# A change to a kernel

A Trainium2 kernel in raw Bass. Each change is traced through the code before it is run; then its result is given, and at the end why.

## The inputs

From the reference program:

~~~python
kernel_name = 'mk_flamingo_gated_d4_seqx_r8_a0c88b'
~~~

The reference program's inputs, by name, type and shape:

~~~text
x: float32 [8, 256, 128]
ctx_1024: float32 [8, 256, 128]
g_xattn: float32 [4]
g_ffn: float32 [4]
L0_xattn_random_features: float32 [8, 32]
L0_ffn_W_qkv: float32 [128, 384]
L0_ffn_b_qkv: float32 [384]
L0_ffn_W_gate: float32 [128, 8]
L0_ffn_b_gate: float32 [8]
L0_ffn_W_experts: float32 [8, 128, 128]
L0_ffn_b_experts: float32 [8, 128]
L1_xattn_Wq: float32 [128, 512]
L1_xattn_Wkv: float32 [128, 1024]
L1_xattn_Wout: float32 [512, 128]
L1_xattn_bout: float32 [128]
L1_ffn_w_router: float32 [128, 8]
L1_ffn_fc1_w: float32 [8, 128, 256]
L1_ffn_fc2_w: float32 [8, 128, 128]
L1_ffn_gate_w: float32 [128, 256]
L1_ffn_up_w: float32 [128, 256]
L1_ffn_down_w: float32 [256, 128]
L2_xattn_Wq: float32 [128, 128]
L2_xattn_bq: float32 [128]
L2_xattn_Wk: float32 [128, 128]
L2_xattn_bk: float32 [128]
L2_xattn_Wv: float32 [128, 128]
L2_xattn_bv: float32 [128]
L2_xattn_Wo: float32 [128, 128]
L2_xattn_bo: float32 [128]
L2_ffn_shared_w1: float32 [128, 512]
L2_ffn_shared_b1: float32 [512]
L2_ffn_shared_w2: float32 [512, 128]
L2_ffn_shared_b2: float32 [128]
L2_ffn_router_w: float32 [128, 8]
L2_ffn_router_b: float32 [8]
L2_ffn_exp_w1: float32 [8, 128, 512]
L2_ffn_exp_b1: float32 [8, 512]
L2_ffn_exp_w2: float32 [8, 512, 128]
L2_ffn_exp_b2: float32 [8, 128]
L3_xattn_Wq: float32 [128, 128]
L3_xattn_bq: float32 [128]
L3_xattn_Wk: float32 [128, 128]
L3_xattn_bk: float32 [128]
L3_xattn_Wv: float32 [128, 128]
L3_xattn_bv: float32 [128]
L3_xattn_Wo: float32 [128, 128]
L3_xattn_bo: float32 [128]
L3_ffn_sim_matrix: float32 [128, 16]
L3_ffn_gates: float32 [16]
L3_ffn_q_proj: float32 [16, 128, 128]
L3_ffn_k_proj: float32 [16, 128, 128]
L3_ffn_v_proj: float32 [16, 128, 128]
L3_ffn_o_proj: float32 [16, 128, 128]
~~~

## The kernel

This version passes the check below. Parts that the changes do not touch are left out, as marked.

~~~python
from contextlib import ExitStack
import numpy as np
import concourse.bass as bass
from concourse import mybir
F32, BF16 = mybir.dt.float32, mybir.dt.bfloat16
ACT = mybir.ActivationFunctionType
ALU = mybir.AluOpType
AX = mybir.AxisListType
NB, T, D = 8, 256, 128
P = 128
NT = T // P
H, HD = 16, 8
# ... lines 13 to 21 left out
RF_SCALE = float(D) ** -0.25
# ... lines 23 to 64 left out
        self.sem, self.total = sem, 0
# ... lines 66 to 69 left out
    def at(self, n):
        return self.counter.sem, self.base + n
    def one(self):
        return self.counter.sem, 1
# ... lines 74 to 93 left out
    def sb(self, name, shape, dtype=F32):
        if name not in self.bufs:
            self.bufs[name] = self.ctx.enter_context(self.nc.sbuf_tensor(name, shape, dtype))
        return self.bufs[name]
# ... lines 98 to 103 left out
        sem = self.ctx.enter_context(self.nc.semaphore(name))
        self.lasting = max(self.lasting, sem.num)
        return sem
    def sem(self, name, steps):
        if name not in self.sems:
            sem = self.block_ctx.enter_context(self.nc.semaphore(name))
            self.first = sem.num if self.first is None else min(self.first, sem.num)
            self.last = sem.num if self.last is None else max(self.last, sem.num)
            self.sems[name] = Counter(sem)
        return Signal(self.sems[name], steps)
# ... lines 114 to 127 left out
def split(k, pool, source, parts, done, first):
    k.nc.gpsimd.tensor_tensor(source, source, parts[:, 0, :], ALU.subtract).then_inc(*done.one())
# ... lines 130 to 132 left out
    k.nc.gpsimd.tensor_tensor(parts[:, 2, :], source, parts[:, 1, :], ALU.subtract).then_inc(*done.one())
# ... lines 134 to 165 left out
class Units:
# ... lines 167 to 172 left out
    def at(self, s, lag, r):
        u, rest = divmod(s - self.first - r, self.rounds)
        return u - lag if s >= self.first and rest == 0 and 0 <= u - lag < self.count else -1
    def close(self, s):
        return s - self.closing_from if s >= self.closing_from else -1
class TopSelect(Units):
    OPS = 4
    def top_buffers(self, k, buf, n, count, rounds):
        self.ring = 1 if self.banks[0] is self.banks[1] else 2
        self.work, self.rest = buf.work, k.sb("top_rest", [P, NT, T])
        self.lead, self.eight = k.sb("top_lead", [P, 2, NT, 8]), k.sb("top_eight", [P, NT, 8])
        self.top, self.rest_done = k.sem(n + "top", self.OPS * count * rounds), k.sem(n + "rest", count)
# ... lines 185 to 218 left out
    def exp_scores(self, act, u):
# ... lines 220 to 226 left out
        for j in range(NT):
            e = self.k.nc.scalar.activation(self.p[:, u % 2, j, :], self.banks[u % 2][:, j * T:(j + 1) * T], ACT.Exp,
                                            bias=self.nmax[:, u, j:j + 1])
        e.then_inc(*self.exp_done.one())
    def exp_rest(self, act, u):
# ... lines 232 to 236 left out
        for j in range(NT):
            e = self.k.nc.scalar.activation(self.rest[:, j, :], self.work[:, u % 2, j, :], ACT.Exp, bias=self.nmax[:, u, j:j + 1])
        e.then_inc(*self.rest_done.one())
    def keep_top(self, pool, u):
        pool.wait_ge(*self.rest_done.at(u + 1))
        v = self.p[:, u % 2, :, :]
        self.k.nc.gpsimd.tensor_tensor(v, v, self.rest[:, :, :], ALU.subtract).then_inc(*self.p_ready.one())
# ... lines 244 to 253 left out
    def copy_pT(self, act, u):
# ... lines 255 to 259 left out
        self.k.nc.scalar.activation(self.pT[:, u % 2, :, :], self.banks[2][:, :], ACT.Copy).then_inc(*self.pT_copied.one())
class LayerNorm:
    def __init__(self, k, side, tag, x, bank):
        self.k, self.x, self.bank = k, x, bank
# ... lines 264 to 299 stand in the diff
    RING = 4
    def __init__(self, k, side, x, ctxT, ctx_tok, banks, load, start=None):
        self.name = "performer"
        self.k, self.x, self.ctxT, self.ctx_tok, self.banks, self.load, self.start = k, x, ctxT, ctx_tok, banks, load, start
        self.ln = LayerNorm(k, side, "a", x, banks[0])
# ... lines 305 to 374 left out
            for j in range(NT):
                for g in range(NG):
                    self.k.turn(b[j][:, g * P:(g + 1) * P], self.oT[:, g, j * P:(j + 1) * P]).then_inc(*self.back.one())
# ... lines 378 to 384 stand in the diff
                                     scale=RF_SCALE).then_inc(*self.exp_ready.one())
        if s == 2:
            for half in range(2):
                act.wait_ge(*self.proj_ready.at(NG + 2 * half + 2))
                nc.scalar.activation(self.qf[:, 2 * half:2 * half + 2, :], b[half][:, :], ACT.Exp,
                                     scale=RF_SCALE).then_inc(*self.exp_ready.one())
# ... lines 391 to 397 left out
        if u >= 0:
# ... lines 399 to 401 left out
            nc.scalar.activation(self.a[u % 4], b[u % 2][:, 0:3 * P], ACT.Copy).then_inc(*self.a_copied.one())
        u = self.at(s, 3, 0)
        if u >= 0 and u % HG == HG - 1:
            g = u // HG
            act.wait_ge(*self.pv_done.at(2 * g + 2))
            nc.scalar.activation(self.oT[:, g, :], b[2][:, (g % 2) * T:(g % 2 + 1) * T], ACT.Copy).then_inc(*self.oT_copied.one())
    def act_q1(self, act, u):
# ... lines 409 to 412 left out
        self.k.nc.scalar.activation(self.q1[:, u % self.RING, :], self.qf[:, g, :], ACT.Identity, bias=w["group_eps"][:, a:a + 1],
                                    scale=w["group_rows"][:, a:a + 1]).then_inc(*self.q1_ready.one())
# ... lines 415 to 421 stand in the diff
            nc.gpsimd.tensor_copy(self.v[:, :, :, 0:HD],
                                  self.ctx_tok[:, :, :].rearrange("p j (h d) -> p j h d", d=HD)).then_inc(*self.v_ready.one())
        if s == 2:
            for half in range(2):
                pool.wait_ge(*self.exp_ready.at(half + 1))
                v = self.kf[:, 2 * half:2 * half + 2, :]
                nc.gpsimd.tensor_scalar(v, v, 1e-4, 1.0, ALU.add, ALU.mult).then_inc(*self.kf_ready.one())
        u = self.at(s, 2, 0)
        if u >= 0 and u % 2 == 1:
            pool.wait_ge(*self.a_copied.at(u + 1))
            v = self.a_pairs[u // 2 % 2]
            nc.gpsimd.tensor_tensor(v, v, self.k.w["tri"].unsqueeze(1).unsqueeze(1).broadcast_to([P, 2, 2, P]),
                                    ALU.mult).then_inc(*self.a_masked.one())
    def dve(self, dve, s):
        nc = self.k.nc
# ... lines 437 to 445 stand in the diff
            t = [self.banks[j][:, :].rearrange("p (h c) -> p h c", c=PAD) for j in range(NT)]
            self.chain.mark(*(v.tensor_scalar(self.den[:, j, :], t[j][:, :, HD], 1.0 / M_RF, None, ALU.mult) for j in range(NT)))
# ... lines 448 to 452 left out
            self.chain.mark(v.tensor_tensor(self.den[:, :, :], self.den[:, :, :], self.tiny[:, :, :], ALU.add))
# ... lines 454 to 463 left out
            self.chain.mark(v.scalar_tensor_tensor(out=self.x[:, :, :], in0=self.o[:, :, :], scalar=self.k.tg[:, 0:1],
                                                   in1=self.x[:, :, :], op0=ALU.mult, op1=ALU.add))
            yield
            self.chain.ready(dve)
class HeadsStart(Units):
    def __init__(self, k, side, layer, x, ctxT, banks, tops, before):
        self.name = f"start{layer}"
        self.k, self.x, self.ctxT, self.banks, self.layer, self.tops, self.before = k, x, ctxT, banks, layer, tops, before
        self.ln = LayerNorm(k, side, "d", x, banks[0])
# ... lines 473 to 480 left out
    def pe(self, pe, s):
        nc, w, b, L = self.k.nc, self.k.w, self.banks, self.layer
        if s == 0:
            self.before.wait_banks(pe)
# ... lines 485 to 495 left out
    def act(self, act, s):
        nc, w, b, L = self.k.nc, self.k.w, self.banks, self.layer
        if s == 0:
            act.wait_ge(*self.proj.at(1))
            nc.scalar.activation(self.k32, b[2][:, 0:T], ACT.Identity, bias=w[f"bk{L}"]).then_inc(*self.leading.one())
            nc.scalar.activation(self.k_parts[:, 0, :], b[2][:, 0:T], ACT.Identity, bias=w[f"bk{L}"]).then_inc(*self.proj_copied.one())
            act.wait_ge(*self.proj.at(2))
            nc.scalar.activation(self.tops.heads_v[:, :, :, 0:HD], b[3][:, 0:NT * D].rearrange("p (j h d) -> p j h d", j=NT, d=HD),
                                 ACT.Copy).then_inc(*self.proj_copied.one())
        if s == 1:
            self.ln.act(act)
        if s == 2:
            act.wait_ge(*self.proj.at(3))
            scaled = self.k.bq_scaled[f"bq{L}"][:, :]
            nc.scalar.activation(self.q32, b[1][:, 0:T], ACT.Identity, bias=scaled, scale=HD ** -0.5).then_inc(*self.leading.one())
            nc.scalar.activation(self.q_parts[:, 0, :], b[1][:, 0:T], ACT.Identity, bias=scaled,
                                 scale=HD ** -0.5).then_inc(*self.proj_copied.one())
            act.wait_ge(*self.proj_copied.at(3))
    def pool(self, pool, s):
        if s == 0:
            v = self.tops.heads_v
            self.k.nc.gpsimd.memset(v[:, :, :, HD:HD + 1], 1.0).then_inc(*self.padded.one())
            self.k.nc.gpsimd.memset(v[:, :, :, HD + 1:], 0.0).then_inc(*self.padded.one())
            self.ln.pool(pool)
            pool.wait_ge(*self.padded.at(2))
            pool.wait_ge(*self.leading.at(1))
            pool.wait_ge(*self.proj_copied.at(1))
            split(self.k, pool, self.k32, self.k_parts, self.split, 0)
        if s == 2:
            pool.wait_ge(*self.leading.at(2))
            pool.wait_ge(*self.proj_copied.at(3))
            split(self.k, pool, self.q32, self.q_parts, self.split, PARTS)
# ... lines 528 to 535 stand in the diff
        self.previous, self.start = previous, start
        self.k, self.banks, self.topk, self.tops, self.before = k, banks, topk, tops, before
        buf = TopSpace(k)
# ... lines 539 to 569 left out
    def copy_pT(self, act, u):
# ... lines 571 to 575 left out
        self.k.nc.scalar.activation(self.pT[u % 4], self.banks[2][:, :].rearrange("p (k t) -> p k t", k=NT),
                                    ACT.Copy).then_inc(*self.pT_copied.one())
# ... lines 578 to 594 left out
    def act(self, act, s):
# ... lines 596 to 612 left out
        if u >= 0 and u % HG == HG - 1:
            g = u // HG
            act.wait_ge(*self.pv_done.at(g + 1))
            if g == 0 and self.before is not None:
                act.wait_ge(*self.before.back.at(NT))
            self.k.nc.scalar.activation(self.oT[:, g, :], self.banks[3][:, (g % 2) * T:(g % 2 + 1) * T],
                                        ACT.Copy).then_inc(*self.oT_copied.one())
            if g == NG - 1:
                act.wait_ge(*self.oT_copied.at(NG))
    def pool(self, pool, s):
        u = self.at(s, 0, 0)
        if u >= 0:
            self.negative_max(pool, u)
        u = self.at(s, 1, 2)
        if u >= 0:
            self.keep_top(pool, u)
# ... lines 629 to 633 left out
class HeadsEnd(Units):
    def __init__(self, k, side, layer, x, bank, gate, tops=None, gated=None):
        self.name = f"end{layer}"
        self.tops, self.gated = tops, gated
        self.k, self.x, self.bank, self.layer, self.gate = k, x, bank, layer, gate
# ... lines 639 to 671 left out
    def act(self, act, s):
        if s == 2:
            act.wait_ge(*self.o_turned.at(1))
            self.k.nc.scalar.activation(self.otT[:, :], self.bank[:, 0:T], ACT.Copy).then_inc(*self.otT_ready.one())
    def pool(self, pool, s):
        pass
# ... lines 678 to 694 left out
class PlainHeads(Units):
    RING = 4
    def __init__(self, k, side, layer, x, ctxT, banks, tag, gate=None, router=None, before=None, start=None, gated=None):
# ... lines 698 to 700 left out
        self.before, self.start = before, start
        self.order = "kqv" if ctxT is None else "kvq"
        self.ln = LayerNorm(k, side, tag, x, banks[0])
# ... lines 704 to 758 left out
    def pe(self, pe, s):
# ... lines 760 to 762 left out
        if s == 0 and self.before is not None:
            self.before.wait_banks(pe)
# ... lines 765 to 834 left out
            nc.vector.tensor_tensor(self.o[:, j, :].rearrange("p (h d) -> p h d", d=HD), t[j][:, :, 0:HD],
                                    self.rden[:, j, :].unsqueeze(2).broadcast_to([P, H, HD]),
                                    ALU.mult).then_inc(*self.o_ready.one())
# ... lines 838 to 844 stand in the diff
                e = nc.scalar.activation(self.v[:, :, :, 0:HD], b[1][:, 0:NT * D].rearrange("p (j h d) -> p j h d", j=NT, d=HD),
                                         ACT.Copy)
            elif what == "k":
                bias = self.k.w[f"bk{L}"]
                nc.scalar.activation(self.k32, b[2][:, 0:T], ACT.Identity, bias=bias).then_inc(*self.leading.one())
                e = nc.scalar.activation(self.stack.k_parts[:, 0, :], b[2][:, 0:T], ACT.Identity, bias=bias)
            else:
                bias = self.k.bq_scaled[f"bq{L}"][:, :]
                nc.scalar.activation(self.q32, b[3][:, 0:T], ACT.Identity, bias=bias, scale=HD ** -0.5).then_inc(*self.leading.one())
                e = nc.scalar.activation(self.stack.q_parts[:, 0, :], b[3][:, 0:T], ACT.Identity, bias=bias, scale=HD ** -0.5)
# ... lines 855 to 867 left out
        if u >= 0:
# ... lines 869 to 871 left out
            for j in range(NT):
                e = nc.scalar.activation(self.p[:, u % 2, j, :], b[u % 2][:, j * T:(j + 1) * T], ACT.Exp,
                                         bias=self.nmax[:, u, j:j + 1])
            e.then_inc(*self.exp_done.one())
        u = self.at(s, 2, 0)
        if u >= 0:
# ... lines 878 to 880 left out
            nc.scalar.activation(self.pT[u % 4], b[2][:, :].rearrange("p (k t) -> p k t", k=NT), ACT.Copy).then_inc(*self.pT_copied.one())
        u = self.at(s, 3, 0)
        if u >= 0 and u % HG == HG - 1:
            g = u // HG
            act.wait_ge(*self.pv_done.at(g + 1))
            nc.scalar.activation(self.oT[:, g, :], b[3][:, (g % 2) * T:(g % 2 + 1) * T], ACT.Copy).then_inc(*self.oT_copied.one())
        if self.close(s) == 3:
            act.wait_ge(*self.o_turned.at(1))
            nc.scalar.activation(self.otT[:, :], b[2][:, 0:T], ACT.Copy).then_inc(*self.otT_ready.one())
    def load_stack(self, act, u):
        if u >= self.RING:
            act.wait_ge(*self.scores.at(u - self.RING + 1))
# ... lines 893 to 899 stand in the diff
                pool.wait_ge(*self.leading.at(first + 1))
                pool.wait_ge(*self.proj_copied.at(number + 1))
                split(self.k, pool, (self.k32, self.q32)[first], (self.stack.k_parts, self.stack.q_parts)[first], self.split, PARTS * first)
    def dve(self, dve, s):
        nc = self.k.nc
# ... lines 905 to 913 stand in the diff
            yield from self.rt.dve_choose(dve)
        u = self.at(s, 1, 0)
# ... lines 916 to 920 left out
        if c == 2:
            yield from self.dve_normalise(dve)
        if c == 5:
            dve.wait_ge(*self.out_ps.at(1))
            self.chain.mark(nc.vector.scalar_tensor_tensor(
                out=self.x[:, :, :], in0=self.banks[3][:, 0:NT * D].rearrange("p (j d) -> p j d", j=NT),
                scalar=self.k.tg[:, self.gate:self.gate + 1], in1=self.x[:, :, :], op0=ALU.mult, op1=ALU.add))
            yield
            self.chain.ready(dve)
class WideStart(Units):
    def __init__(self, k, side, x, ctxT, banks, tops, before, weights=None, wide=None):
        self.name = "start1"
        self.wide = wide
        self.k, self.x, self.ctxT, self.banks, self.tops, self.before, self.weights = k, x, ctxT, banks, tops, before, weights
        self.ln = LayerNorm(k, side, "d", x, banks[0])
# ... lines 936 to 940 left out
    def pe(self, pe, s):
        nc, w, b = self.k.nc, self.k.w, self.banks
        if s == 0:
            if self.weights is not None:
                pe.wait_ge(self.weights, 16)
            self.before.wait_banks(pe)
# ... lines 947 to 961 left out
    def act(self, act, s):
        nc, b = self.k.nc, self.banks
        if s == 0:
            if self.wide is not None:
                act.wait_ge(*self.wide.pv_done.at(H1))
            for half in range(2):
                act.wait_ge(*self.proj.at(2 * half + 2))
                nc.scalar.activation(self.tops.kT[:, 2 * half:2 * half + 2, :], b[2 + half][:, :],
                                     ACT.Copy).then_inc(*self.proj_copied.one())
        if s == 1:
            for j in range(NT):
                act.wait_ge(*self.proj.at(4 + j + 1))
                nc.scalar.activation(self.tops.wide_v[:, j, :, 0:HD1], b[2 + j][:, :].rearrange("p (h d) -> p h d", d=HD1),
                                     ACT.Copy).then_inc(*self.proj_copied.one())
            self.ln.act(act)
        if s == 2:
            for half in range(2):
                act.wait_ge(*self.proj.at(6 + 2 * half + 2))
                nc.scalar.activation(self.tops.qT[:, 2 * half:2 * half + 2, :], b[1 + half][:, :], ACT.Copy,
                                     scale=HD1 ** -0.5).then_inc(*self.proj_copied.one())
            act.wait_ge(*self.proj_copied.at(6))
    def pool(self, pool, s):
        if s == 0:
            if self.wide is not None:
                pool.wait_ge(*self.wide.pv_done.at(H1))
            self.k.nc.gpsimd.memset(self.tops.wide_v[:, :, :, HD1:], 1.0).then_inc(*self.padded.one())
            self.ln.pool(pool)
            pool.wait_ge(*self.padded.at(1))
# ... lines 990 to 997 stand in the diff
        self.name = "wide"
        self.previous, self.start = previous, start
        self.k, self.banks, self.tops, self.before = k, banks, tops, before
# ... lines 1001 to 1046 left out
    def act(self, act, s):
        u = self.at(s, 1, 1)
        if u >= 0:
            self.exp_rest(act, u)
        u = self.at(s, 0, 1)
        if u >= 0:
            self.exp_scores(act, u)
        u = self.at(s, 1, 4)
        if u >= 0:
            self.copy_pT(act, u)
        u = self.at(s, 2, 0)
        if u >= 0:
            act.wait_ge(*self.rden_ready.at(u + 1))
            if u == 0 and self.before is not None:
                act.wait_ge(*self.before.back.at(NT))
            for j in range(NT):
                e = self.k.nc.scalar.activation(self.o[:, j, u * HD1:(u + 1) * HD1],
                                                self.banks[3][:, j * (HD1 + 1):j * (HD1 + 1) + HD1],
                                                ACT.Copy, scale=self.rden[:, u, j:j + 1])
            e.then_inc(*self.o_ready.one())
            if u == H1 - 1:
                act.wait_ge(*self.o_ready.at(H1))
    def pool(self, pool, s):
        u = self.at(s, 0, 0)
        if u >= 0:
            self.negative_max(pool, u)
        u = self.at(s, 1, 2)
        if u >= 0:
            self.keep_top(pool, u)
# ... lines 1076 to 1085 left out
class WideEnd(Units):
# ... lines 1087 to 1112 left out
    def act(self, act, s):
        if s == 0:
            for j in range(NT):
                act.wait_ge(*self.back.at(j + 1))
                self.k.nc.scalar.activation(self.otT[:, j, :, :], self.banks[j][:, :], ACT.Copy).then_inc(*self.otT_ready.one())
    def pool(self, pool, s):
        pass
# ... lines 1120 to 1127 left out
class WideEndInOneBank(Units):
    def __init__(self, k, side, x, bank, gate, rest, tops=None, mix=None):
        self.name = "end1"
        self.tops, self.mix = tops, mix
        self.k, self.x, self.bank, self.gate = k, x, bank, gate
# ... lines 1133 to 1158 left out
    def act(self, act, s):
        if s < NT:
            act.wait_ge(*self.back.at(s + 1))
            self.k.nc.scalar.activation(self.otT[:, s, :, :], self.bank[:, :], ACT.Copy).then_inc(*self.otT_ready.one())
    def pool(self, pool, s):
        pass
# ... lines 1165 to 1172 left out
class Router:
    def __init__(self, k, side, tag, kind, lhsT, weight, bias, bank, t_bank=None):
        self.k, self.kind, self.lhsT, self.weight, self.bias, self.bank, self.t_bank = k, kind, lhsT, weight, bias, bank, t_bank
# ... lines 1176 to 1188 left out
        if t_bank is not None:
            self.turned, self.combT_ready = k.sem(n + "turned", 1), k.sem(n + "combT", 1)
# ... lines 1191 to 1268 left out
class LinearExperts(Units):
    PART = 4
    def __init__(self, k, side, x, out, att, banks, gate, stored=None):
# ... lines 1272 to 1306 left out
    def act(self, act, s):
        u = self.at(s, 0, 0)
        if u >= 0:
            j, part = divmod(u, self.parts)
            if u == 0:
                act.wait_ge(*self.att.o_ready.at(NT))
            act.wait_ge(*self.y_ps.at(u + 1))
            for i in range(self.PART):
                e = self.PART * part + i
                ins = self.k.nc.scalar.activation(self.terms[:, j, e, :], self.banks[2 + part][:, i * D:(i + 1) * D], ACT.Copy,
                                                  scale=self.rt.comb[:, j, e:e + 1])
            ins.then_inc(*self.taken.one())
    def pool(self, pool, s):
        u = self.at(s, 0, 0)
        if u >= 0 and u % self.parts == self.parts - 1:
            j = u // self.parts
            pool.wait_ge(*self.taken.at(u + 1))
            half = E8 // 2
            while half:
                upper, lower = self.terms[:, j, half:2 * half, :], self.terms[:, j, 0:half, :]
                self.k.nc.gpsimd.tensor_tensor(lower, lower, upper, ALU.add).then_inc(*self.added.one())
                half //= 2
                pool.wait_ge(*self.added.at(4 * j + {2: 1, 1: 2, 0: 3}[half]))
            pool.wait_ge(*self.att.o_ready.at(NT))
            acc = self.terms[:, j, 0, :]
            self.k.nc.gpsimd.tensor_tensor(acc, acc, self.att.o[:, j, :], ALU.add).then_inc(*self.added.one())
# ... lines 1333 to 1351 left out
class WeightedSum:
# ... lines 1353 to 1356 left out
    def act_first(self, y):
        self.k.nc.scalar.activation(self.acc[:, :, :], y, ACT.Copy).then_inc(*self.taken.one())
    def act_expert(self, act, e, y):
        if e >= 2:
            act.wait_ge(*self.added.at(e - 1))
        for j in range(NT):
            ins = self.k.nc.scalar.activation(self.part[:, e % 2, j, :], y[:, j * D:(j + 1) * D], ACT.Copy,
                                              scale=self.comb[:, j, e:e + 1])
        ins.then_inc(*self.taken.one())
    def pool_expert(self, pool, e):
# ... lines 1367 to 1369 left out
        self.k.nc.gpsimd.tensor_tensor(self.acc[:, :, :], self.acc[:, :, :], self.part[:, e % 2, :, :],
                                       ALU.add).then_inc(*self.added.one())
class GatedExperts(Units):
    def __init__(self, k, side, x, banks, gate):
        self.name = "gated"
        self.k, self.x, self.banks, self.gate = k, x, banks, gate
        self.ln = LayerNorm(k, side, "a", x, banks[0])
        self.rt = Router(k, side, "a", "top", self.ln.yT, "router1", None, banks[2])
        buf = Workspace(k, side)
        self.th, self.hT = buf.p[:, 0, :, :], buf.p[:, 1, :, :]
# ... lines 1380 to 1382 left out
        self.h_ps, self.th_ready, self.u_ready = k.sem(n + "h_ps", 10), k.sem(n + "th", 10), k.sem(n + "u", 10)
        self.hT_ready, self.y_ps = k.sem(n + "hT", 10), k.sem(n + "y_ps", 9)
        self.N = 2 + E8
        self.units(3, self.N, 1, 3, 1)
    def wait_banks(self, pe):
        pe.wait_ge(*self.hT_ready.at(self.N))
# ... lines 1389 to 1391 left out
    def pe(self, pe, s):
# ... lines 1393 to 1399 left out
        if u >= 0:
            if u >= 2:
                pe.wait_ge(*self.hT_ready.at(u - 1))
# ... lines 1403 to 1407 left out
            nc.tensor.matmul(b[u % 2][:, T:2 * T], gw, self.ln.yT[:, :], start=True, stop=True).then_inc(*self.h_ps.one())
        u = self.at(s, 2, 0)
        if u == 1:
            pe.wait_ge(*self.rt.comb_ready.at(1))
            pe.wait_ge(*self.hT_ready.at(2))
# ... lines 1413 to 1417 left out
        if u >= 2:
            pe.wait_ge(*self.hT_ready.at(u + 1))
            if u >= 3:
                pe.wait_ge(*self.sum.taken.at(u - 2))
            for j in range(NT):
                mm = nc.tensor.matmul(b[3 - u % 2][:, j * D:(j + 1) * D], self.hT[:, u % 2, j * P:(j + 1) * P],
                                      w["fc2"][:, (u - 2) * D:(u - 1) * D], start=True, stop=True)
            mm.then_inc(*self.y_ps.one())
    def act(self, act, s):
        nc = self.k.nc
        if s == 1:
            self.ln.act(act)
        if s == 3:
            self.rt.act_exp(act)
        u = self.at(s, 0, 0)
        if u >= 0:
            act.wait_ge(*self.h_ps.at(u + 1))
            if u >= 2:
                act.wait_ge(*self.hT_ready.at(u - 1))
            nc.scalar.activation(self.th[:, u % 2, :], self.banks[u % 2][:, 0:T], ACT.Tanh, scale=0.5).then_inc(*self.th_ready.one())
        u = self.at(s, 2, 0)
        if u == 1:
            act.wait_ge(*self.y_ps.at(1))
            self.sum.act_first(self.banks[2][:, 0:NT * D])
        if u >= 2:
            act.wait_ge(*self.y_ps.at(u))
            self.sum.act_expert(act, u - 2, self.banks[3 - u % 2])
    def pool(self, pool, s):
        if s == 0:
            self.ln.pool(pool)
        u = self.at(s, 3, 0)
        if u >= 2:
            self.sum.pool_expert(pool, u - 2)
    def dve(self, dve, s):
# ... lines 1452 to 1459 stand in the diff
        if u >= 0:
            dve.wait_ge(*self.th_ready.at(u + 1))
            th = self.th[:, u % 2, :]
            nc.vector.scalar_tensor_tensor(out=th, in0=th, scalar=1.0, in1=b[u % 2][:, 0:T], op0=ALU.add,
                                           op1=ALU.mult).then_inc(*self.u_ready.one())
            dve.wait_ge(*self.u_ready.at(u + 1))
            if u >= 2:
                dve.wait_ge(*self.y_ps.at(u - 2 if u > 3 else 1))
            nc.vector.scalar_tensor_tensor(out=self.hT[:, u % 2, :], in0=th, scalar=0.5, in1=b[u % 2][:, T:2 * T],
                                           op0=ALU.mult, op1=ALU.mult).then_inc(*self.hT_ready.one())
        if s == 4:
            yield from self.rt.dve_choose(dve)
        if self.close(s) == 0:
            dve.wait_ge(*self.sum.added.at(E8))
            self.chain.mark(nc.vector.scalar_tensor_tensor(out=self.x[:, :, :], in0=self.sum.acc[:, :, :],
                                                                scalar=self.k.tg[:, self.gate:self.gate + 1], in1=self.x[:, :, :],
                                                                op0=ALU.mult, op1=ALU.add))
            yield
            self.chain.ready(dve)
class GatedInOneBank(Units):
    def __init__(self, k, side, x, bank, gate, rest):
        self.name = "gated"
# ... lines 1482 to 1488 stand in the diff
        self.chain = Chain(k.sem(n + "dve", 1))
        self.h_ps, self.th_ready, self.u_ready = k.sem(n + "h_ps", 10), k.sem(n + "th", 10), k.sem(n + "u", 10)
        self.hT_ready, self.y_ps, self.half_ready = k.sem(n + "hT", 10), k.sem(n + "y_ps", 9), k.sem(n + "half", 10)
        self.N = 2 + E8
        self.units(5, self.N, 2, 1, 1)
    def cuts(self, s):
        return LayerNorm.CUTS if s == 0 else Router.CUTS[self.rt.kind] if s == 6 else 1 if self.close(s) == 0 else 0
    def pe(self, pe, s):
        nc, w, b = self.k.nc, self.k.w, self.bank
# ... lines 1498 to 1503 left out
        if u >= 0:
# ... lines 1505 to 1507 left out
            if u == 1:
                pe.wait_ge(*self.hT_ready.at(1))
# ... lines 1510 to 1516 left out
            nc.tensor.matmul(b[:, T:2 * T], gw, self.ln.yT[:, :], start=True, stop=True).then_inc(*self.h_ps.one())
        u = self.at(s, 0, 1)
        if u == 1:
            pe.wait_ge(*self.hT_ready.at(2))
            for j in range(NT):
                for c in range(2):
                    mm = nc.tensor.matmul(b[:, j * D:(j + 1) * D], self.hT[:, c, j * P:(j + 1) * P],
                                          w["down_w"][:, c * D:(c + 1) * D], start=(c == 0), stop=(c == 1))
            mm.then_inc(*self.y_ps.one())
        if u >= 2:
            pe.wait_ge(*self.hT_ready.at(u + 1))
            for j in range(NT):
                mm = nc.tensor.matmul(b[:, j * D:(j + 1) * D], self.hT[:, u % 2, j * P:(j + 1) * P],
                                      w["fc2"][:, (u - 2) * D:(u - 1) * D], start=True, stop=True)
            mm.then_inc(*self.y_ps.one())
    def act(self, act, s):
        nc = self.k.nc
        if s == 1:
            self.ln.act(act)
        if s == 3:
            self.rt.act_exp(act)
# ... lines 1538 to 1547 stand in the diff
            self.sum.act_first(self.bank[:, 0:NT * D])
        if u >= 2:
            act.wait_ge(*self.y_ps.at(u))
            if u == 2:
                act.wait_ge(*self.rt.comb_ready.at(1))
            self.sum.act_expert(act, u - 2, self.bank)
    def pool(self, pool, s):
        if s == 0:
# ... lines 1556 to 1582 stand in the diff
            dve.wait_ge(*self.sum.added.at(E8))
            self.chain.mark(nc.vector.scalar_tensor_tensor(out=self.x[:, :, :], in0=self.sum.acc[:, :, :],
                                                                scalar=self.k.tg[:, self.gate:self.gate + 1], in1=self.x[:, :, :],
                                                                op0=ALU.mult, op1=ALU.add))
            yield
            self.chain.ready(dve)
class GeluExperts(Units):
    SLOTS = 3
    def __init__(self, k, side, tag, x, banks, gate, w2_slots, slots_free=None):
# ... lines 1592 to 1596 left out
        self.ln = LayerNorm(k, side, tag, x, banks[0])
        self.rt = Router(k, side, tag, "renorm", self.ln.yT, "router2", "br2", banks[2], banks[3])
        buf = Workspace(k, side)
        self.hT = [buf.kT, buf.qT]
# ... lines 1601 to 1603 left out
        self.h_ps, self.hT_ready, self.y_ps = k.sem(n + "h_ps", 18), k.sem(n + "hT", 36), k.sem(n + "y_ps", 9)
        self.N = 1 + E8
        self.units(3, self.N, 2, 4, 1)
    def wait_banks(self, pe):
        pe.wait_ge(*self.hT_ready.at(self.N * FF2))
# ... lines 1609 to 1611 left out
    def pe(self, pe, s):
# ... lines 1613 to 1619 left out
        if u >= 0:
            pe.wait_ge(*self.w1_in[u % self.SLOTS].at(16 * (u // self.SLOTS + 1)))
            for c in range(FF2):
                if u >= 1 and c % 2 == 0:
                    pe.wait_ge(*self.hT_ready.at(FF2 * (u - 1) + c + 2))
                mm = nc.tensor.matmul(b[c // 2][:, (c % 2) * T:(c % 2 + 1) * T], self.k.w1_slots[:, u % self.SLOTS, c * 128:(c + 1) * 128],
                                      self.ln.yT[:, :], start=True, stop=True)
                if c % 2 == 1:
                    mm.then_inc(*self.h_ps.one())
# ... lines 1629 to 1631 left out
        if u >= 0:
# ... lines 1633 to 1636 left out
            pe.wait_ge(*self.hT_ready.at(FF2 * (u + 1)))
            pe.wait_ge(*self.w2_in[u % self.SLOTS].at(16 * (u // self.SLOTS + 1)))
            for j in range(NT):
# ... lines 1640 to 1642 left out
                for c in range(FF2):
                    mm = nc.tensor.matmul(out, self.hT[u % 2][:, c, j * P:(j + 1) * P],
# ... lines 1645 to 1647 left out
    def act(self, act, s):
        nc = self.k.nc
        if s == 1:
            self.ln.act(act)
        if s == 3:
            self.rt.act_exp(act)
        if s == 5:
            self.rt.act_turn(act)
        u = self.at(s, 0, 0)
        if u >= 0:
            for c in range(FF2):
                act.wait_ge(*self.h_ps.at(2 * u + c // 2 + 1))
                if u >= 2 and c == 0:
                    act.wait_ge(*self.y_ps.at(u - 1))
                nc.scalar.activation(self.hT[u % 2][:, c, :], self.banks[c // 2][:, (c % 2) * T:(c % 2 + 1) * T], ACT.Gelu,
                                     bias=self.k.w["b1"][:, u * FF2 + c:u * FF2 + c + 1]).then_inc(*self.hT_ready.one())
        u = self.at(s, 2, 0)
        if u == 0:
            act.wait_ge(*self.y_ps.at(1))
            self.sum.act_first(self.banks[2][:, 0:NT * D])
        if u >= 1:
            act.wait_ge(*self.y_ps.at(u + 1))
            self.sum.act_expert(act, u - 1, self.banks[2 + u % 2])
    def pool(self, pool, s):
        if s == 0:
            self.ln.pool(pool)
        u = self.at(s, 2, 1)
        if u >= 1:
            self.sum.pool_expert(pool, u - 1)
    def dve(self, dve, s):
# ... lines 1678 to 1685 stand in the diff
            yield from self.rt.dve_choose(dve)
        if self.close(s) == 0:
            dve.wait_ge(*self.sum.added.at(E8))
            self.chain.mark(nc.vector.scalar_tensor_tensor(out=self.x[:, :, :], in0=self.sum.acc[:, :, :],
                                                                scalar=self.k.tg[:, self.gate:self.gate + 1], in1=self.x[:, :, :],
                                                                op0=ALU.mult, op1=ALU.add))
            yield
            self.chain.ready(dve)
    def sync(self, sp):
# ... lines 1695 to 1697 left out
        for u in range(self.N):
            if u >= self.SLOTS:
                sp.wait_ge(*self.h_ps.at(FF2 // 2 * (u - self.SLOTS + 1)))
# ... lines 1701 to 1704 left out
class MixedAttention(Units):
    SUM = 6
    def __init__(self, k, side, x, batch, bank, gate):
        self.name = "mixed"
        self.k, self.x, self.batch, self.bank, self.gate = k, x, batch, bank, gate
        self.ln = LayerNorm(k, side, "a", x, bank)
# ... lines 1711 to 1717 left out
        rest = k.sb("mix_rest", [P, 8, T])
# ... lines 1719 to 1726 left out
        self.turned, self.wT_ready, self.parts_ready = k.sem(n + "turned", 1), k.sem(n + "wT", 1), k.sem(n + "parts", 4)
# ... lines 1728 to 1740 left out
    def pe(self, pe, s):
# ... lines 1742 to 1750 left out
        if s == 5:
# ... lines 1752 to 1755 left out
            tr.then_inc(*self.turned.one())
# ... lines 1757 to 1814 left out
    def act(self, act, s):
        nc, b = self.k.nc, self.bank
        if s == 1:
            self.ln.act(act)
            for j in range(NT):
                act.wait_ge(*self.ln.y_ready.at(j + 1))
# ... lines 1821 to 1827 left out
        if s == 5:
            act.wait_ge(*self.turned.at(1))
            nc.scalar.activation(self.wT[:, :], b[:, 0:T], ACT.Copy).then_inc(*self.wT_ready.one())
        i = self.at(s, 0, 0)
        if i >= 0:
            act.wait_ge(*self.wb_ps.at(i + 1))
            nc.scalar.activation(self.wb[:, 2 * i:2 * i + 2, :], b[:, :], ACT.Copy).then_inc(*self.wb_ready.one())
        if self.after_z(s) == self.PAIRS - 1:
            act.wait_ge(*self.qkv_ps.at(1))
            nc.scalar.activation(self.qT, b[:, 0:T], ACT.Copy, scale=D ** -0.5).then_inc(*self.qkv_copied.one())
            nc.scalar.activation(self.kT, b[:, T:2 * T], ACT.Copy).then_inc(*self.qkv_copied.one())
        c = self.close(s)
        if c == 0:
            act.wait_ge(*self.qkv_ps.at(2))
            nc.scalar.activation(self.v[:, :, :], b[:, 0:NT * D], ACT.Copy).then_inc(*self.qkv_copied.one())
# ... lines 1843 to 1847 left out
        if c == 4:
            act.wait_ge(*self.pT_ps.at(1))
            nc.scalar.activation(self.pT, b[:, :].rearrange("p (k t) -> p k t", k=NT), ACT.Copy).then_inc(*self.pT_copied.one())
        if c == 5:
            act.wait_ge(*self.o_ps.at(1))
            nc.scalar.activation(self.oT, b[:, 0:T], ACT.Copy).then_inc(*self.o_copied.one())
# ... lines 1854 to 1856 left out
    def pool(self, pool, s):
# ... lines 1858 to 1860 left out
        if s == 2:
            pool.wait_ge(*self.rn_in.at(1))
            nc.gpsimd.tensor_tensor(self.rn[:, :], self.ssq[:, :], self.k.half[:, 0:NT], ALU.pow).then_inc(*self.rn_ready.one())
        if s == 5:
# ... lines 1865 to 1868 left out
            nc.gpsimd.tensor_tensor(self.left[:, :, :], self.wt[:, :, :], part(0), ALU.subtract).then_inc(*self.parts_ready.one())
# ... lines 1870 to 1872 left out
            nc.gpsimd.tensor_tensor(part(2), self.left[:, :, :], part(1), ALU.subtract).then_inc(*self.parts_ready.one())
# ... lines 1874 to 1882 left out
    def dve(self, dve, s):
        nc, b = self.k.nc, self.bank
        v = nc.vector
        chain = self.chain
# ... lines 1887 to 1893 stand in the diff
            dve.wait_ge(*self.rn_ready.at(1))
            dve.wait_ge(*self.logits.at(1))
            chain.mark(*(v.scalar_tensor_tensor(out=self.lg[:, j, 0:E16], in0=b[:, j * E16:(j + 1) * E16], scalar=self.rn[:, j:j + 1],
                                                in1=self.k.sig[:, :], op0=ALU.mult, op1=ALU.subtract) for j in range(NT)))
# ... lines 1898 to 1952 left out
        if i == self.PAIRS + 1:
            dve.wait_ge(*self.out_ps.at(1))
            for j in range(NT):
                v.scalar_tensor_tensor(out=self.x[:, j, :], in0=b[:, j * D:(j + 1) * D], scalar=self.k.tg[:, self.gate:self.gate + 1],
                                       in1=self.x[:, j, :], op0=ALU.mult, op1=ALU.add).then_inc(*self.x_done.one())
# ... lines 1958 to 1962 left out
class MixedAttentionInManyBanks(MixedAttention):
# ... lines 1964 to 2041 left out
    def act(self, act, s):
# ... lines 2043 to 2045 left out
        if s == 6:
            for n, i in enumerate(self.COPIED):
                act.wait_ge(*self.wb_ps.at(n + 1))
                nc.scalar.activation(self.wb[:, 2 * i:2 * i + 2, :], self.home[i][:, :], ACT.Copy).then_inc(*self.wb_ready.one())
        if s == 7:
            act.wait_ge(*self.qkv_ps.at(1))
            nc.scalar.activation(self.qT, b[:, 0:T], ACT.Copy, scale=D ** -0.5).then_inc(*self.qkv_copied.one())
            nc.scalar.activation(self.kT, b[:, T:2 * T], ACT.Copy).then_inc(*self.qkv_copied.one())
# ... lines 2054 to 2058 left out
        if s == 9:
            act.wait_ge(*self.qkv_ps.at(2))
            nc.scalar.activation(self.v[:, :, :], self.v_bank[:, 0:NT * D], ACT.Copy).then_inc(*self.qkv_copied.one())
        if s == 10:
            act.wait_ge(*self.pT_ps.at(1))
            nc.scalar.activation(self.pT, self.t_bank[:, :].rearrange("p (k t) -> p k t", k=NT), ACT.Copy).then_inc(*self.pT_copied.one())
        if s == 11:
            act.wait_ge(*self.o_ps.at(1))
            nc.scalar.activation(self.oT, b[:, 0:T], ACT.Copy).then_inc(*self.o_copied.one())
    def pool(self, pool, s):
        if s < 6:
            super().pool(pool, s)
        if s == 6:
            for n, i in enumerate(self.LATER):
                pool.wait_ge(*self.wb_ready.at(self.COPIED.index(i) + 1))
                self.times(self.k.nc.gpsimd, i, self.ln.yT[:, :]).then_inc(*self.zp_ready.one())
        if s == 12:
            pool.wait_ge(*self.o_copied.at(1))
            for i in self.LATER:
                self.times(self.k.nc.gpsimd, i, self.oT).then_inc(*self.zo2_ready.one())
# ... lines 2079 to 2129 left out
        self.k, self.batch, self.load, self.first, self.rest = k, i, k.sem("load", 48), first, rest
# ... lines 2131 to 2160 left out
    def __init__(self, k, top_banks, tops, before, previous=None, start=None):
# ... lines 2162 to 2174 left out
        x, spare = k.x[i % 3], k.sb("mix_rest", [P, 8, T])
# ... lines 2176 to 2187 left out
    def __init__(self, k, top_banks, tops, before, previous=None, start=None):
# ... lines 2189 to 2192 left out
    assert order is None or [order.count(letter) for letter in "QPM"] == [len(lane) for lane in lanes + [[]]][0:3]
# ... lines 2194 to 2247 left out
def flamingo(nc, dram):
    with ExitStack() as ctx:
# ... lines 2250 to 2261 left out
        at = 0
# ... lines 2263 to 2280 left out
        head_sq, least = Workspace(k, "P").p[:, 0, 0, :], k.sb("setup_least", [P, 1])
        least1, simsq, simn = k.sb("setup_least1", [1, 1]), *(k.sb("mix_gt", [P, NT, E16])[:, i, :] for i in range(2))
        th, ones = k.sb("mix_wt", [P, NT, E16])[:, 0, :], k.sb("top_p", [P, 2, NT, T])[:, 0, 0, 0:P]
# ... lines 2284 to 2372 left out
        wide, rest, mix, loads = None, None, None, None
        lanes, syncs = {"Q": [], "P": [], "M": []}, []
        for i in range(2, NB):
# ... lines 2376 to 2381 left out
            rest = RestOfChunk2(k, i - 1, even, zero.start, heads.top, first.gated)
            lanes["Q"] += heads.steps() + wide.steps()
            lanes["P"] += zero.steps() + rest.steps()
# ... lines 2385 to 2456 left out
~~~

## The check

Each version is built for the chip and then run in the instruction-level simulator with its race detector on. The run must end, and the outputs must be finite and agree with the reference within bounds. A version can fail by a data race, a semaphore race, a deadlock, NaN or inf, wrong values, a read of memory that it has not written, or a refusal by the build. The simulator fills memory that was never written with NaN and refuses most reads of bytes that still belong to an earlier tile.

## Change 1, to the kernel above

~~~diff
--- before.py
+++ after.py
@@ -264,36 +264,44 @@
         self.y, self.yT = k.sb(f"y{side}", [P, NT, D]), k.sb(f"yT{side}", [P, T])
         self.stats, self.mv = k.sb(f"ln_stats{side}", [P, NT, 6]), k.sb(f"ln_mv{side}", [P, NT, 2])
         self.var, self.rstd = k.sb(f"ln_var{side}", [P, NT]), k.sb(f"ln_rstd{side}", [P, NT])
+        self.shift = k.sb(f"ln_shift{side}", [P, NT])
         n = f"ln{side}{tag}_"
         self.chain = Chain(k.sem(n + "dve", 4))
-        self.var_ready, self.rstd_ready = k.sem(n + "var_ready", 1), k.sem(n + "rstd_ready", 1)
+        self.var_ready, self.scales = k.sem(n + "var_ready", 1), k.sem(n + "scales", 3)
         self.y_ready, self.turned, self.yT_ready = k.sem(n + "y_ready", 2), k.sem(n + "turned", 2), k.sem(n + "yT_ready", 1)
     CUTS = 2
-    def dve_stats(self, dve):
+    def dve_stats(self, dve, before=None):
         nc = self.k.nc
         self.chain.mark(*(nc.vector.bn_stats(self.stats[:, j, :], self.x[:, j, :]) for j in range(NT)))
         yield
         self.chain.ready(dve)
+        if before is not None:
+            dve.wait_ge(*before.scales.at(3))
         self.chain.mark(*(nc.vector.bn_aggr(self.mv[:, j, :], self.stats[:, j, :]) for j in range(NT)))
         yield
         self.chain.ready(dve)
         nc.vector.tensor_scalar(self.var[:, :], self.mv[:, :, 1], 1e-5, None, ALU.add).then_inc(*self.var_ready.one())
-    def dve_scale(self, dve, before=None):
+    def pool(self, pool, before=None):
+        pool.wait_ge(*self.var_ready.at(1))
         if before is not None:
-            dve.wait_ge(*before.turned.at(NT))
-        dve.wait_ge(*self.rstd_ready.at(1))
-        for j in range(NT):
-            self.k.nc.vector.tensor_scalar(self.y[:, j, :], self.x[:, j, :], self.mv[:, j, 0:1], self.rstd[:, j:j + 1],
-                                           ALU.subtract, ALU.mult).then_inc(*self.y_ready.one())
-    def pool(self, pool):
-        pool.wait_ge(*self.var_ready.at(1))
+            pool.wait_ge(*before.y_ready.at(NT))
+        self.k.nc.gpsimd.tensor_scalar(self.shift[:, :], self.mv[:, :, 0], -1.0, 1.0, ALU.mult, ALU.mult).then_inc(*self.scales.one())
         self.k.nc.gpsimd.tensor_tensor(self.rstd[:, :], self.var[:, :], self.k.half[:, 0:NT],
-                                       ALU.pow).then_inc(*self.rstd_ready.one())
+                                       ALU.pow).then_inc(*self.scales.one())
+        pool.wait_ge(*self.scales.at(2))
+        self.k.nc.gpsimd.tensor_tensor(self.shift[:, :], self.shift[:, :], self.rstd[:, :],
+                                       ALU.mult).then_inc(*self.scales.one())
     def pe(self, pe):
         for j in range(NT):
             pe.wait_ge(*self.y_ready.at(j + 1))
             self.k.turn(self.bank[:, j * P:(j + 1) * P], self.y[:, j, :]).then_inc(*self.turned.one())
-    def act(self, act):
+    def act(self, act, before=None):
+        if before is not None:
+            act.wait_ge(*before.turned.at(NT))
+        act.wait_ge(*self.scales.at(3))
+        for j in range(NT):
+            self.k.nc.scalar.activation(self.y[:, j, :], self.x[:, j, :], ACT.Identity, bias=self.shift[:, j:j + 1],
+                                        scale=self.rstd[:, j:j + 1]).then_inc(*self.y_ready.one())
         act.wait_ge(*self.turned.at(NT))
         self.k.nc.scalar.activation(self.yT[:, :], self.bank[:, 0:T], ACT.Copy).then_inc(*self.yT_ready.one())
 class Performer(Units):
@@ -378,7 +386,7 @@
     def act(self, act, s):
         nc, b = self.k.nc, self.banks
         if s == 1:
-            self.ln.act(act)
+            self.ln.act(act, self.start and self.start.ln)
             for half in range(2):
                 act.wait_ge(*self.proj_ready.at(2 * half + 2))
                 nc.scalar.activation(self.kf[:, 2 * half:2 * half + 2, :], b[2 + half][:, :], ACT.Exp, bias=self.k.kbias[:, 0:1],
@@ -415,7 +423,7 @@
     def pool(self, pool, s):
         nc = self.k.nc
         if s == 0:
-            self.ln.pool(pool)
+            self.ln.pool(pool, self.start and self.start.ln)
             if self.load is not None:
                 pool.wait_ge(*self.load.at(3 * 16))
             nc.gpsimd.tensor_tensor(self.ksq, self.ctxT[:, :], self.ctxT[:, :], ALU.mult).then_inc(*self.ksq_ready.one())
@@ -437,9 +445,7 @@
         if s == 0:
             if self.load is not None:
                 dve.wait_ge(*self.load.at(3 * 16))
-            yield from self.ln.dve_stats(dve)
-        if s == 1:
-            self.ln.dve_scale(dve, self.start and self.start.ln)
+            yield from self.ln.dve_stats(dve, self.start and self.start.ln)
         if self.close(s) == 2:
             v = nc.vector
             dve.wait_ge(*self.back.at(NT * NG))
@@ -528,8 +534,6 @@
     def dve(self, dve, s):
         if s == 0:
             yield from self.ln.dve_stats(dve)
-        if s == 1:
-            self.ln.dve_scale(dve)
 class HeadsTop(TopSelect):
     def __init__(self, k, layer, banks, tops, topk, before, previous=None, start=None):
         self.name = f"heads{layer}"
@@ -838,7 +842,7 @@
     def act(self, act, s):
         nc, b, L = self.k.nc, self.banks, self.layer
         if s == 1:
-            self.ln.act(act)
+            self.ln.act(act, self.start and self.start.ln)
         for what in self.projected(s):
             act.wait_ge(*self.proj.at(self.order.index(what) + 1))
             if what == "v":
@@ -893,7 +897,7 @@
         self.stack.load(act, u, self.stacked)
     def pool(self, pool, s):
         if s == 0:
-            self.ln.pool(pool)
+            self.ln.pool(pool, self.start and self.start.ln)
         for what in self.projected(s):
             if what != "v":
                 first, number = ("k", "q").index(what), self.order.index(what)
@@ -905,9 +909,7 @@
         if s == 0:
             if self.gated is not None:
                 dve.wait_ge(*self.gated.chain.done.at(1))
-            yield from self.ln.dve_stats(dve)
-        if s == 1:
-            self.ln.dve_scale(dve, self.start and self.start.ln)
+            yield from self.ln.dve_stats(dve, self.start and self.start.ln)
         if self.rt is not None and s == 3:
             self.rt.dve_max(dve)
         if self.rt is not None and s == 4:
@@ -990,8 +992,6 @@
     def dve(self, dve, s):
         if s == 0:
             yield from self.ln.dve_stats(dve)
-        if s == 1:
-            self.ln.dve_scale(dve)
 class WideTop(TopSelect):
     topk = 64
     def __init__(self, k, banks, tops, before, previous=None, start=None):
@@ -1452,8 +1452,6 @@
         nc, b = self.k.nc, self.banks
         if s == 0:
             yield from self.ln.dve_stats(dve)
-        if s == 1:
-            self.ln.dve_scale(dve)
         if s == 3:
             self.rt.dve_max(dve)
         u = self.at(s, 1, 0)
@@ -1482,7 +1480,7 @@
         self.k, self.x, self.bank, self.gate = k, x, bank, gate
         self.ln = LayerNorm(k, side, "a", x, bank)
         self.rt = Router(k, side, "a", "top", self.ln.yT, "router1", None, bank)
-        self.th, self.hT = rest[:, 0, :], rest[:, 1:3, :]
+        self.th, self.hT, self.halves = rest[:, 0, :], rest[:, 1:3, :], rest[:, 6:8, :]
         self.sum = WeightedSum(k, side, "a", self.rt.comb, rest[:, 3, :].rearrange("p (j d) -> p j d", j=NT),
                                rest[:, 4:6, :].rearrange("p e (j d) -> p e j d", j=NT))
         n = f"moe{side}_"
@@ -1538,10 +1536,11 @@
         u = self.at(s, 0, 0)
         if u >= 0:
             act.wait_ge(*self.h_ps.at(u + 1))
-            nc.scalar.activation(self.hT[:, u % 2, :], self.bank[:, T:2 * T], ACT.Copy, scale=0.5).then_inc(*self.half_ready.one())
             if u >= 1:
                 act.wait_ge(*self.hT_ready.at(u))
             nc.scalar.activation(self.th, self.bank[:, 0:T], ACT.Tanh, scale=0.5).then_inc(*self.th_ready.one())
+            nc.scalar.activation(self.halves, self.bank[:, :].rearrange("p (c t) -> p c t", c=2), ACT.Copy,
+                                 scale=0.5).then_inc(*self.half_ready.one())
         u = self.at(s, 0, 1)
         if u == 1:
             act.wait_ge(*self.y_ps.at(1))
@@ -1556,27 +1555,23 @@
             self.ln.pool(pool)
         u = self.at(s, 0, 0)
         if u >= 0:
+            nc = self.k.nc
+            pool.wait_ge(*self.th_ready.at(u + 1))
+            nc.gpsimd.tensor_scalar(self.th, self.th, 1.0, 2.0, ALU.add, ALU.mult).then_inc(*self.u_ready.one())
             pool.wait_ge(*self.half_ready.at(u + 1))
-            pool.wait_ge(*self.u_ready.at(u + 1))
-            hT = self.hT[:, u % 2, :]
-            self.k.nc.gpsimd.tensor_tensor(hT, hT, self.th, ALU.mult).then_inc(*self.hT_ready.one())
+            pool.wait_ge(*self.u_ready.at(2 * u + 1))
+            nc.gpsimd.tensor_tensor(self.th, self.th, self.halves[:, 0, :], ALU.mult).then_inc(*self.u_ready.one())
+            pool.wait_ge(*self.u_ready.at(2 * u + 2))
+            nc.gpsimd.tensor_tensor(self.hT[:, u % 2, :], self.th, self.halves[:, 1, :], ALU.mult).then_inc(*self.hT_ready.one())
         u = self.at(s, 0, 1)
         if u >= 2:
             self.sum.pool_expert(pool, u - 2)
     def dve(self, dve, s):
-        nc, b = self.k.nc, self.bank
+        nc = self.k.nc
         if s == 0:
             yield from self.ln.dve_stats(dve)
-        if s == 1:
-            self.ln.dve_scale(dve)
         if s == 3:
             self.rt.dve_max(dve)
-        u = self.at(s, 0, 0)
-        if u >= 0:
-            dve.wait_ge(*self.half_ready.at(u + 1))
-            dve.wait_ge(*self.th_ready.at(u + 1))
-            nc.vector.scalar_tensor_tensor(out=self.th, in0=self.th, scalar=1.0, in1=b[:, 0:T], op0=ALU.add,
-                                           op1=ALU.mult).then_inc(*self.u_ready.one())
         if s == 6:
             yield from self.rt.dve_choose(dve)
         if self.close(s) == 0:
@@ -1678,8 +1673,6 @@
         nc, b = self.k.nc, self.banks
         if s == 0:
             yield from self.ln.dve_stats(dve)
-        if s == 1:
-            self.ln.dve_scale(dve)
         if s == 3:
             self.rt.dve_max(dve)
         if s == 4:
@@ -1887,7 +1880,6 @@
         if s == 0:
             yield from self.ln.dve_stats(dve)
         if s == 1:
-            self.ln.dve_scale(dve)
             dve.wait_ge(*self.ssq_ready.at(NT))
             v.tensor_scalar(self.ssq[:, :], self.ssq[:, :], 1e-24, None, ALU.max).then_inc(*self.rn_in.one())
         if s == 3:
~~~

### Trace

1. Diff in order.
 - LayerNorm: adds `ln_shift{side}` [128,2]; `rstd_ready` (1) becomes `scales` (3); `dve_scale` goes; `y` is now written by ACT from `shift` and `rstd`; Pool makes both; `before` waits move to DVE (`scales.at(3)`), Pool (`y_ready.at(2)`) and ACT (`turned.at(2)`).
 - Performer and PlainHeads pass `self.start.ln` to all three engines. HeadsStart, WideStart, GatedExperts, GeluExperts and MixedAttention lose `dve_scale`.
 - GatedInOneBank: adds `halves = rest[:, 6:8, :]`; ACT does Tanh, then copies the whole bank times 0.5; Pool does three operations in place of one; DVE leaves the unit. `u_ready` gets other increments.

2. LayerNorm values. `shift = -mean`, then `shift *= rstd`; ACT gives `rstd*x + shift = (x-mean)*rstd`. Pool increments `scales` at shift, rstd and product: three, matching the declared 3. The product waits for `at(2)`, and both earlier increments come from Pool operations on the same semaphore, so 2 means both are done. ACT waits for 3. `shift` is written before it is read. The operands are SBUF, legal for Pool; bias and scale are [128,1] columns, legal for ACT. The values agree.

3. Can `mv` or `var` be overwritten while Pool reads them? With `before`, DVE waits for `before.scales.at(3)` ahead of `bn_aggr`, which closes `mv`, and `var` follows on the same engine. Can `shift` and `rstd` be overwritten while ACT reads them? Pool waits for `before.y_ready.at(2)`. Can `y` be overwritten under PE? ACT waits for `before.turned.at(2)`. These close the printed overlap. Units without `before` rest on the schedule of lanes, which is left out; where such a unit has a residual update of its own, it comes after results that depend on `yT`.

4. Is there a cycle through ACT? Performer and PlainHeads call `ln.act` first in `s == 1`. WideStart's ACT waits for `proj.at(5)` and `proj.at(6)` before it makes `y`. A cycle would need PE to turn `y` before it issues those projections; those PE lines are left out, so this stays open without being a finding.

5. GatedInOneBank, arithmetic. Before: `(th+1)*g` times `0.5*u`. After: `(th+1)*2`, times `0.5*g`, times `0.5*u`, which is `0.5*(th+1)*g*u`. Equal. `tensor_scalar(... 1.0, 2.0, ALU.add, ALU.mult)` has that order. `bank[:, :]` is 512 fp32 seen as [2,256], one 2 KiB bank; `halves` is also [2,256].

6. `rest[:, 6:8, :]`: `mix_rest` is allocated as [P, 8, T], and slots 0, 1:3, 3 and 4:6 are taken by th, hT, acc and part. Slots 6 and 7 are in bounds and disjoint if the passed `rest` is that buffer; the call is left out. ACT writes halves before it increments `half_ready`, and Pool waits for that before reading.

7. Reuse across units. For u=0, ACT has no hT wait. For u=1, `hT_ready.at(1)` precedes both Tanh and the copy, so Pool's last reads of th and halves are done. For u=9, `at(9)` does the same. The bank: PE waits for `hT_ready`, which Pool raises only after `half_ready.at(u+1)` and `th_ready.at(u+1)`, so both bank reads are over. For hT slot u%2, Pool's write follows `h_ps.at(u+1)`, and PE issued the previous y matmuls ahead of that h matmul; the Trainium skill's TensorE page says matmuls complete in program order. These close.

8. Counts of `u_ready`. The increments are in
 `nc.gpsimd.tensor_scalar(self.th, ...).then_inc(*self.u_ready.one())` and
 `nc.gpsimd.tensor_tensor(self.th, self.th, self.halves[:, 0, :], ALU.mult).then_inc(*self.u_ready.one())`.
 That is two per unit. u=0: waits for 1 and 2. u=4: waits for 9 and 10. u=9: waits for 19 and 20. N = 2 + 8 = 10 units, 20 increments. The declaration is unchanged: `k.sem(n + "u", 10)`. Before the diff DVE incremented once per unit, exactly 10.

9. Does the declared 10 matter? `Counter` starts with `total` 0, `k.sem` returns `Signal(self.sems[name], steps)` on the existing counter when the name exists, and `at(n)` returns `self.base + n`. The body that sets base is left out, but a base apart from n, with a total and a number of steps, is only of use when a later signal of the same name starts where the declared steps of the earlier one ended. Other declarations match real counts, such as `OPS * count * rounds` and the new `scales` 3.

10. Is the name reused? `n = f"moe{side}_"` carries no batch number. The main loop runs `for i in range(2, NB)`, adds steps to shared lanes, and builds `RestOfChunk2(..., first.gated)` for each batch. `rest` comes from `mix_rest`, shared across batches. So repeated gated units on one side are the evident structure, though the constructor call and semaphore clears are left out.

11. Follow the second instance. Base is 10, while the semaphore ends the first at 20. At u=0, Pool waits for 10+1=11 and 10+2=12. The value is at least 20 before its first operation, so neither wait holds. The second operation reads `th` as the first writes it, and the third reads `th` as the second writes it. At u=4 it waits for 19 and 20, still met. At u=5 it waits for 21 and 22, while the value is already about 30. No wait ever holds again. `half_ready.at(u+1)` orders only ACT against Pool, and does not order Pool's own writes.

12. Does Pool's own queue order suffice? The Trainium skill's GPSIMD page warns that completion of one instruction does not hold back the next; only cores reading foreign partitions see stale bytes, yet the kernel itself waits between dependent Pool operations throughout, and the check's detector looks for accesses nothing orders. The read after write on `th` has lost its only fence. `hT_ready` cannot serve, as it comes after. Waits satisfied too soon cannot deadlock, and all increments come from Pool in one stream, so the finding is an unordered access more than a contested increment.

13. Weighing. The LayerNorm move closes in the printed lines, with the hidden PE order in WideStart a lesser risk. The 20 increments against a declared 10 harm any second unit of that name. The forecast is a data race on `th` in the second gated-in-one-bank unit; a pass would need each unit to have a fresh semaphore.

Verdict before the run: it fails with a data race (chance of passing: 17 in 100).

### Result

The version failed with a data race.

~~~text
RaceCondition: Single-core race (core 0)
READ(mix_rest) without proper synchronization with prior op WRITE(mix_rest) which is Pool instruction #367, but this READ is only synchronized with Pool instructions through #364.
Prior Instruction I-30148 :  PL TensorScalarPtr wait:S[moeM_th]>=11 out=[dt.float32@mix_rest_set:[[2048, 128], [1, 256]]] in=[dt.float32@mix_rest_set:[[2048, 128], [1, 256]], 1, 2] op0=AluOpType.add reverse0=False op1=AluOpType.mult reverse1=False apply_transpose=False is_tensor_scalar_addr=False is_scalar_tensor_tensor=False is_tensor_tensor_scan=False negate_second_output=False  update:S[moeM_u]++1
Current Instruction I-30151 :  PL TensorTensor wait:S[moeM_u]>=11 out=[dt.float32@mix_rest_set:[[2048, 128], [1, 256]]] in=[dt.float32@mix_rest_set:[[2048, 128], [1, 256]], dt.float32@mix_rest_set+1536:[[2048, 128], [1, 256]]] op=AluOpType.mult  update:S[moeM_u]++1
~~~

## Trying a fix

Steps 8 and 11 found it: `S[moeM_u]>=11` is the second unit's `at(1)` over a base of 10, already met by 20 increments, so I-30151 reads `mix_rest` before I-30148 is counted. The declaration must supply 20 steps; the waits themselves are right.

~~~diff
--- before.py
+++ after.py
@@ -1486,5 +1486,5 @@
         n = f"moe{side}_"
         self.chain = Chain(k.sem(n + "dve", 1))
-        self.h_ps, self.th_ready, self.u_ready = k.sem(n + "h_ps", 10), k.sem(n + "th", 10), k.sem(n + "u", 10)
+        self.h_ps, self.th_ready, self.u_ready = k.sem(n + "h_ps", 10), k.sem(n + "th", 10), k.sem(n + "u", 20)
         self.hT_ready, self.y_ps, self.half_ready = k.sem(n + "hT", 10), k.sem(n + "y_ps", 9), k.sem(n + "half", 10)
         self.N = 2 + E8
~~~

With 20 declared steps, the second unit's base is 20 and its first waits become 21 and 22, each met only by the Pool operation it follows. Later units advance alike, and no buffer or semaphore is added. What remains is a second fault behind the first: ACT's write of `y` in a left-out order of PE work, or another use of slots 6 and 7 of `mix_rest`. The first gated unit ran clean, which favours a pass. Chance of passing: 82 in 100.

The patched version passed the check.

The run confirms that 20 declared steps remove the race and that no second fault stood behind it in the simulator; the patched version was not run on a chip. The patch cures the fault: each wait on `u_ready` again means the Pool operation before it. It adds no instruction or wait and gives up no part of the change. The one hunk was tested alone, and the printed code shows no other place to mend.

## Why change 1 failed

The deciding rule is that the declared steps set the next instance's base, as `Signal(self.sems[name], steps)` and `self.base + n` suggest and the failing and passing runs bear out. Before the change DVE added 1 per unit, exactly the declared 10, so the single wait for `u_ready.at(u + 1)` fitted in every instance.

On the chip, both operands cover the same 128 partitions from the same start, so each Q7 core reads what it wrote itself. The GPSIMD page of the Trainium skill describes stale reads across different cores, so likely only the checker objects (not run).

The trace in hindsight. Steps 8 and 11 decided it and hold. Step 9 inferred the left-out base arithmetic and step 10 the reuse of the name; the message's two waits for 11, on `moeM_th` and on `moeM_u`, bear out both, as `moeM_th` rises once per unit. Step 6 (`rest` being `mix_rest`) is settled by the message's buffer name. The open doubt of step 4, the order in WideStart, is settled as far as the simulator goes, since the patched version passed with that code.

To carry over. When a change alters the number of increments on a semaphore whose name serves several instances, recount increments per instance against the declared number of steps, then work out the second instance's first wait: too small a declaration lets it pass at once, and too large a one can leave it waiting for increments that never come.
